# A change to a kernel

A Trainium2 kernel in raw Bass. Each change is traced through the code before it is run; then its result is given, and at the end why.

## The inputs

From the reference program:

~~~python
kernel_name = 'mk_conv_seq_d4_conv_nhwc768_r2_fec910'
~~~

The reference program's inputs, by name, type and shape:

~~~text
x: float32 [2, 64, 64, 384]
L0_conv_w1: float32 [2, 8, 48, 48]
L0_conv_b1: float32 [2, 8, 48]
L0_conv_w2: float32 [2, 8, 48, 48]
L0_conv_b2: float32 [2, 8, 48]
L1_conv_w1: float32 [2, 8, 48, 48]
L1_conv_b1: float32 [2, 8, 48]
L1_conv_w2: float32 [2, 8, 48, 48]
L1_conv_b2: float32 [2, 8, 48]
L2_conv_w1: float32 [8, 48, 48, 2]
L2_conv_b1: float32 [8, 48, 2]
L2_conv_w2: float32 [8, 48, 48, 2]
L2_conv_b2: float32 [8, 48, 2]
L3_conv_w1: float32 [2, 8, 48, 48]
L3_conv_b1: float32 [2, 8, 48]
L3_conv_w2: float32 [2, 8, 48, 48]
L3_conv_b2: float32 [2, 8, 48]
~~~

## The kernel

This version passes the check below. Parts that the changes do not touch are left out, as marked.

~~~python
import numpy as np
B, H, W, C = 2, 64, 64, 384
NB = 8
BS = C // NB
P = 128
NT = C // P
HP = H // 2
KW = W // 2 + 1
Q = 64
TOK = H * W
BANK = 512
BANKS = 8
ONE = BS
HALF = 64
MROWS = HALF + BS
LAMBDA = 0.01
S1_GROUP = 3
S1_UNITS = -(-HP // S1_GROUP)
T_GROUP = BANK // P
T1_UNITS = -(-KW // T_GROUP)
M_GROUP = BANK // H
M_SIZES = [M_GROUP, M_GROUP, 6, 6, 5]
STEPS = NB // 2 * len(M_SIZES)
TB = BS // NT
INV_UNITS = Q * H // BANK
S5_ORDER = [*range(1, INV_UNITS), 0]
TILE_PARTS = 4
PAIRS = -(-KW // 2)
EVEN = C // 2 + 1
MIDDLE = P // 2 + 1
PREP_OPERANDS, PREP_STEPS = 6, 10
VECTOR_DIFFS = 2
TAIL = 3 * INV_UNITS
def group(n, size, total):
    return n * size, min(size, total - n * size)
def forward_order():
    s1 = [[("S1", t, g) for g in range(S1_UNITS)] for t in range(NT)]
    t1 = [[("T1", t, g) for g in range(T1_UNITS)] for t in range(NT)]
    return s1[0] + s1[1] + t1[0] + s1[2] + t1[1] + t1[2]
def inverse_order():
    s5, t2, s6 = ([[(s, t, u) for u in units] for t in range(NT)]
                  for s, units in (("S5", S5_ORDER), ("T2", range(INV_UNITS)), ("S6", range(INV_UNITS))))
    return s5[0] + s5[1] + t2[0] + t2[1] + s6[0] + s5[2] + s6[1] + t2[2] + s6[2]
def step_of(n):
    g = n // (NB // 2)
    return n % (NB // 2), sum(M_SIZES[:g]), M_SIZES[g]
def s2_units(n):
    return -(-step_of(n)[2] // T_GROUP)
def s2_group(n, u):
    return group(u, -(-step_of(n)[2] // s2_units(n)), step_of(n)[2])
def conv_order():
    mid = []
    for n in range(STEPS + 2):
        if n < STEPS:
            mid += [("S2", n, u) for u in range(s2_units(n))]
        for lag, s in ((1, "S3"), (2, "S4")):
            if 0 <= n - lag < STEPS:
                mid += [(s, n - lag, 0), (s, n - lag, 1)]
    return forward_order() + mid + inverse_order()
def hartley_order():
    def cols(m):
        return range(group(m, 2, KW)[1])
    mid = [("F2", 0, k) for k in cols(0)] + [("CF", 0)]
    for m in range(PAIRS):
        mid += [("TJ", m, 0), ("TJ", m, 1)]
        if m + 1 < PAIRS:
            mid += [("F2", m + 1, k) for k in cols(m + 1)]
        mid += [("H1", m, 0), ("H1", m, 1)]
        if m + 1 < PAIRS:
            mid += [("CF", m + 1)]
        mid += [("H2", m)]
        if m > 0:
            mid += [("CI", m - 1, "even"), ("CI", m - 1, "odd")]
    mid += [("CI", PAIRS - 1, "even"), ("CI", PAIRS - 1, "odd")]
    return forward_order() + mid + inverse_order()
class Counts:
    VECTOR = {"S4", "T2", "S6", "CF", "H2", ("CI", "odd")}
    SCALAR = {"S1", "S2", "S3", "F2", "TJ", "H1", ("CI", "even"), "S5 of tile 2"}
    def __init__(self, order):
        self.order = order
        self.unit, self.by, self.emptied = {}, {}, {}
        self.bank, self.before, holds = {}, {}, {}
        skip = -len(order) % BANKS
        jump = order.index(("T1", 0, 0))
        for n, key in enumerate(order):
            b = (n if n < jump else n + skip) % BANKS
            self.bank[key], self.before[key] = b, holds.get(b)
            holds[b] = key
        self.vec = self.act = 0
        for n, key in enumerate(order):
            self.unit[key] = n
            kinds = {key[0], (key[0], key[-1]), f"{key[0]} of tile {key[1]}"}
            self.by[key] = ("vec" if kinds & self.VECTOR else "act" if kinds & self.SCALAR
                            else ("vec", "act")[key[2] % 2])
            if self.by[key] == "vec":
                self.vec += 1
                self.emptied[key] = self.vec
            else:
                self.act += 1
                self.emptied[key] = self.act
        self.fills = len(order)
def slots():
    return np.array([NT * m + t for t in range(NT) for m in range(TB)])
def constants():
    def cos(a, n):
        return np.cos(2 * np.pi * (a % n) / n).round(17) + 0.0
    def sin(a, n):
        a = a % n
        s = np.sin(2 * np.pi * a / n)
        return np.where((2 * a) % n == 0, 0.0, s)
# ... lines 111 to 142 left out
    odd = np.zeros(C, bool)
# ... lines 144 to 148 left out
    inv_c = np.zeros((2, HALF, NB // 2, C))
# ... lines 150 to 155 left out
def build(nc, x, consts, fwd_c_dram, inv_c_dram, conv_w3, conv_w4, conv_bias, l1_w3, l1_w3_bias, l1_q, l1_e, l1_t,
# ... lines 157 to 162 left out
    ALU = mybir.AluOpType
    ACT = mybir.ActivationFunctionType
    conv, dht = Counts(conv_order()), Counts(hartley_order())
    ctx = ExitStack()
    with ctx:
        def sb(name, shape):
            return ctx.enter_context(nc.sbuf_tensor(name, shape, F32))
        def sem(name):
            return ctx.enter_context(nc.semaphore(name))
        def dram(name, shape):
            return nc.dram_tensor(name, shape, F32, kind="Internal").ap()
# ... lines 174 to 176 left out
        l1_first = dram("l1_first", (MROWS, NB * MROWS))
        l1_second = dram("l1_second", (MROWS, NB * HALF))
        X = sb("X", [P, NT, HP, P])
        mid_at = nc.sbuf_base
        mid = sb("mid", [P, NB * HALF * KW])
        D = sb("D", [P, KW, C])
        ring = sb("ring", [P, 2 * P * KW])
        const = sb("const", [P, consts.shape[1]])
        Bpad = mid[:, 0:NB * HALF * KW].rearrange("p (k b s) -> p k b s", b=NB, s=HALF)
        Bpair = mid[:, 0:NB * HALF * KW].rearrange("p (k a n) -> p k a n", a=NB // 2, n=P)
        Bm = mid[:, 0:KW * C].rearrange("p (k c) -> p k c", c=C)
        tables = mid[:, KW * C:KW * C + (NT + NB // 2) * C]
        warm = sb("warm", [P, 2 + NT])
        def cst(name):
            at, n = const_at[name]
            return const[:, at:at + n]
        identity, dft_w, dft_h, dft_h_uv = (cst(n) for n in ("identity", "dft_w", "dft_h", "dft_h_uv"))
        def A(t):
            return ring[:, (t % 2) * P * KW:(t % 2 + 1) * P * KW].rearrange("p (r k) -> p r k", k=KW)
        def E(t):
            at = (t % 2) * P * HP
            return ring[:, at:at + P * HP].rearrange("p (r h) -> p r h", h=HP)
# ... lines 199 to 201 left out
        inv_w_parts = ctx.enter_context(nc.sbuf_tensor("inv_w_parts", [P, 2, 2, P], F32R))
        def G(t, part):
            return g_parts[part][:, (t % 2) * HP * P:(t % 2 + 1) * HP * P]
        def in_ring(sizes):
            at, views = 0, []
            for n in sizes:
                views.append(ring[:, at:at + n])
                at += n
            assert at <= 2 * P * KW
            return views
        W3, W4 = NB * MROWS, NB * 2 * BS
        modes0, modes1, hidden0, hidden1, clip0, clip1, w3, w4, bias = in_ring([2 * BANK] * 4 + [M_GROUP * BS] * 2 + [W3, W4, NB])
        modes, hidden, clip = (modes0, modes1), (hidden0, hidden1), (clip0, clip1)
        assert 4 * 2 * BANK + 2 * M_GROUP * BS >= P * KW
        w3 = w3.rearrange("p (b r) -> p b r", r=MROWS)
        w4 = w4.rearrange("p (b r) -> p b r", r=2 * BS)
        UV, J0, J1, pair0, pair1, hid0, hid1, shrunk0, shrunk1, clip_l1, w3_l1, w4_l1, flipped0, flipped1 = in_ring(
            [NT * P, NB * MROWS, NB * MROWS] + [BANK] * 7 + [NB * MROWS, NB * HALF, C, C])
        assert NT * P + 2 * NB * MROWS + 7 * BANK >= P * KW
        UV = UV.rearrange("p (t n) -> p t n", n=P)
        J = [v.rearrange("p (b r) -> p b r", r=MROWS) for v in (J0, J1)]
        pair, hid, shrunk, flipped = (pair0, pair1), (hid0, hid1), (shrunk0, shrunk1), (flipped0, flipped1)
        w3_l1 = w3_l1.rearrange("p (b r) -> p b r", r=MROWS)
        w4_l1 = w4_l1.rearrange("p (b r) -> p b r", r=HALF)
        fwd_c = tables[:, 0:NT * C].rearrange("p (t c) -> p t c", c=C)
        inv_c = tables[:, NT * C:].rearrange("p (g c) -> p g c", c=C)
        def tile_in_D(t):
            return Dflat[:, t * HP * P:(t + 1) * HP * P]
        def tile_in_X(t):
            return X[:, t].rearrange("p h c -> p (h c)")
        Dflat = D[:, :, :].rearrange("p k c -> p (k c)")
        Xflat = X[:, :, :, :].rearrange("p t h c -> p (t h c)")
        prep, prep_at, at = {}, {}, 0
# ... lines 235 to 240 left out
        def load_prep(eng, first, src, loaded):
            parts, n_rows, n = src.shape
            dst = Xflat[0:n_rows, prep_at[first]:prep_at[first] + parts * n]
            eng.dma_start(dst.rearrange("p (a c) -> p a c", c=n), src.rearrange("a p c -> p a c")).then_inc(loaded, 16)
        bank = [ctx.enter_context(nc.psum_tensor(f"bank{i}", [P, BANK], F32)) for i in range(BANKS)]
        filled = sem("filled")
        vec_emptied = sem("vec_emptied")
        act_emptied = sem("act_emptied")
        high_written = sem("high_written")
        matrix_high = sem("matrix_high")
        matrix_low = sem("matrix_low")
        clipped = sem("clipped")
        consts_loaded = sem("consts_loaded")
        prep_loaded = sem("prep_loaded")
        prep_t_loaded = sem("prep_t_loaded")
        prep_v_loaded = sem("prep_v_loaded")
        prep_v_step = sem("prep_v_step")
        prep_step = sem("prep_step")
# ... lines 259 to 262 left out
        tables_loaded = sem("tables_loaded")
# ... lines 264 to 280 left out
        def wait_stored(eng, t, results, differences):
            if results > 0:
                eng.wait_ge(stored[t], 16 * TILE_PARTS * results)
            if differences > 0:
                eng.wait_ge(difference_stored[t], 16 * differences)
        def part_rows(c):
            return slice(c * HP // TILE_PARTS, (c + 1) * HP // TILE_PARTS)
        def rows(a):
            return a.rearrange("(h p) c -> p h c", p=P)
        class Pass:
            def __init__(self, layer, plan, number, fills, vec, act, copies=None):
                self.t2_units = number * (NT * INV_UNITS)
                self.copies = copies
                self.layer, self.plan = layer, plan
                self.fills, self.vec, self.act = fills, vec + BANKS, act + 1
                self.scale_in = 1.0 if layer in (0, 1) else 0.5 / H
                self.scale_out = [1.0 / TOK, 2.0 / (B * TOK * C), 2.0 / H, 1.0 / H][layer]
                self.inv_h = cst("inv_h_dht" if layer == 1 else "inv_h")
                self.inv_w = inv_w_parts[:, 1 if layer == 1 else 0]
            def bank(self, key):
                return bank[self.plan.bank[key]]
            def fill_of(self, key):
                return self.fills + self.plan.unit[key] + 1
            def wait_filled(self, eng, key):
                eng.wait_ge(filled, self.fill_of(key))
            def wait_emptied(self, eng, *keys):
                for engine, emptied, before in (("vec", vec_emptied, self.vec), ("act", act_emptied, self.act)):
                    counts = [self.plan.emptied[key] for key in keys if self.plan.by[key] == engine]
                    if counts:
                        eng.wait_ge(emptied, before + max(counts))
            def wait_bank(self, pe, key, *others):
                before = self.plan.before[key]
                if before is None:
                    pe.wait_ge(vec_emptied, self.vec - BANKS + self.plan.bank[key] + 1)
                    self.wait_emptied(pe, *others)
                else:
                    self.wait_emptied(pe, *others, before)
            def wait_all(self, eng, stage, t):
                self.wait_emptied(eng, *[key for key in self.plan.order if key[:2] == (stage, t)])
        def pass_l0(i):
            return Pass(0, conv, i, i * conv.fills, i * conv.vec, i * conv.act, i * NT + NT)
        def pass_l1(i):
            return Pass(1, dht, i + 2, i * dht.fills + 2 * conv.fills, i * dht.vec + 2 * conv.vec,
                        i * dht.act + 2 * conv.act, i * NT + (B + 1) * NT)
        def pass_l23(i, layer):
            n = layer - 2
            return Pass(layer, conv, i * 2 + (4 + n), i * (2 * conv.fills) + (2 * conv.fills + 2 * dht.fills + n * conv.fills),
                        i * (2 * conv.vec) + (2 * conv.vec + 2 * dht.vec + n * conv.vec),
                        i * (2 * conv.act) + (2 * conv.act + 2 * dht.act + n * conv.act), i * NT + (2 * B + 1) * NT)
        def mlp_passes_before(i, layer):
            return i if layer == 0 else i * 2 + layer
        CLIPS = 2 * STEPS
        def clips_before(i, layer):
            if layer == 0:
                return i * CLIPS
            if layer == 1:
                return i * PAIRS + 2 * CLIPS
            return i * (2 * CLIPS) + (2 * PAIRS + layer * CLIPS)
        block = ctx.enter_context(nc.Block())
        @block.sync
        def _(sp):
            sp.dma_start(const[:, :], consts).then_inc(consts_loaded, 16)
            def load(src, t):
                dst = tile_in_D(t).rearrange("p (h c) -> p h c", c=P)
                for c, loaded in enumerate(x_loaded[t]):
                    h = part_rows(c) if t == 0 else slice(0, HP)
                    sp.dma_start(dst[:, h], rows(src)[:, h, t * P:(t + 1) * P]).then_inc(loaded, 16)
            def store_difference(n, t):
                sp.wait_ge(differed[t], TILE_PARTS * n)
                sp.dma_start(rows(second_in)[:, :, t * P:(t + 1) * P], X[:, t]).then_inc(difference_stored[t], 16)
            for i in range(B):
                if i > 0:
                    sp.wait_ge(filled, pass_l0(i).fills - TAIL)
                for t in range(NT):
                    load(x[i], t)
            sp.wait_ge(filled, pass_l1(0).fills - TAIL)
            for t in range(NT):
                wait_stored(sp, t, 1, 0)
                load(after_l0[0], t)
            def load_tables(p):
                sp.wait_ge(filled, p.fills)
                sp.dma_start(tables[:, 0:NT * C], fwd_c_dram).then_inc(tables_loaded, 16)
                sp.dma_start(tables[:, NT * C:], inv_c_dram).then_inc(tables_loaded, 16)
            load_tables(pass_l1(0))
            for t in range(NT - 1):
                store_difference(1, t)
            for t in range(NT):
                wait_stored(sp, t, B, 0)
            for i in range(B):
                p = pass_l1(i)
                if i > 0:
                    sp.wait_ge(filled, p.fills - TAIL)
                    for t in range(NT):
                        wait_stored(sp, t, B, 1)
                        load(second_in, t)
                    load_tables(p)
                p.wait_filled(sp, ("T1", 1, T1_UNITS - 1))
                image = after_l0[i].rearrange("(h w) c -> h w c", w=W)
                for m in range(PAIRS):
# ... lines 380 to 418 left out
            def free_tiles(results, differences):
                for t in range(NT):
                    wait_stored(pool, t, results, differences)
                    nc.gpsimd.memset(warm[:, 2 + t:3 + t], 0.0).then_inc(x_free[t], 1)
            def store_part(dst, t, c):
                h = part_rows(c)
                pool.dma_start(rows(dst)[:, h, t * P:(t + 1) * P], X[:, t, h]).then_inc(stored[t], 16)
            def store(p, dst, results, differences):
                for t in range(NT):
                    for c in range(TILE_PARTS):
                        p.wait_emptied(pool, ("S6", t, (c + 1) * INV_UNITS // TILE_PARTS - 1))
                        store_part(dst, t, c)
                free_tiles(results, differences)
# ... lines 432 to 444 left out
            def zero_pads(p):
                if p.fills > 0:
                    pool.wait_ge(filled, p.fills)
                nc.gpsimd.memset(Bpad[:, :, :, BS:], 0.0).then_inc(pads_zeroed, 1)
# ... lines 449 to 484 left out
        def _(pe):
# ... lines 486 to 501 left out
                def t1(t):
                    p.wait_all(pe, "S1", t)
                    for g in range(T1_UNITS):
                        key = ("T1", t, g)
                        p.wait_bank(pe, key)
                        k0, nk = group(g, T_GROUP, KW)
                        for k in range(nk):
                            mm = nc.tensor.transpose(p.bank(key)[:, k * P:(k + 1) * P], A(t)[:, :, k0 + k], identity)
                        mm.then_inc(filled, 1)
# ... lines 511 to 516 left out
            def inverse(p):
                def s5(t):
                    for u in S5_ORDER:
                        key = ("S5", t, u)
                        kws = [0, KW - 1, 1, 2, 3] if u == 0 else range(4 * u, 4 * u + 4)
                        steps = [n for n in range(STEPS) if n % (NB // 2) == NB // 2 - 1
                                 and step_of(n)[1] <= max(kws)]
                        p.wait_bank(pe, key, *([("S4", steps[-1], 1)] if t == 0 and p.layer != 1 else []))
                        at = 0
                        for k in kws:
                            rhs = p.inv_h[:, 2 * H:3 * H] if k in (0, KW - 1) else p.inv_h[:, 0:2 * H]
                            n = rhs.shape[1]
                            mm = nc.tensor.matmul(p.bank(key)[:, at:at + n], D[:, k, t * P:(t + 1) * P], rhs,
                                                  start=True, stop=True)
                            at += n
                        mm.then_inc(filled, 1)
                def t2(t):
                    p.wait_all(pe, "S5", t)
                    for u in range(INV_UNITS):
                        key = ("T2", t, u)
                        p.wait_bank(pe, key)
                        for k in range(T_GROUP):
                            mm = nc.tensor.transpose(p.bank(key)[:, k * P:(k + 1) * P], E(t)[:, :, u * T_GROUP + k],
                                                     identity)
                        mm.then_inc(filled, 1)
                def s6(t):
                    if t == 0:
                        pe.wait_ge(matrix_low, 2)
                    for u in range(INV_UNITS):
                        key = ("S6", t, u)
                        p.wait_bank(pe, key, ("T2", t, u))
                        products = ((0, 0), (1, 0), (0, 1))
                        for n, (matrix, g) in enumerate(products):
                            mm = nc.tensor.matmul(p.bank(key)[:, :], p.inv_w[:, matrix],
                                                  G(t, g)[:, u * BANK:(u + 1) * BANK],
                                                  start=n == 0, stop=n == len(products) - 1)
                        mm.then_inc(filled, 1)
                s5(0)
                s5(1)
                t2(0)
                t2(1)
                s6(0)
                s5(2)
                s6(1)
                t2(2)
                s6(2)
            def mlp(p, i):
                def s2(n):
                    a, k0, nk = step_of(n)
                    for u in range(s2_units(n)):
                        key = ("S2", n, u)
                        at, cols = s2_group(n, u)
                        units = sorted({(k0 + at) // T_GROUP, (k0 + at + cols - 1) // T_GROUP})
                        p.wait_bank(pe, key, *([("T1", NT - 1, g) for g in units] if a == 0 else []))
                        for k in range(cols):
                            mm = nc.tensor.matmul(p.bank(key)[:, k * P:(k + 1) * P], Bpair[:, k0 + at + k, a], dft_h,
                                                  start=True, stop=True)
                        mm.then_inc(filled, 1)
                def s3(n):
                    a, _, nk = step_of(n)
                    p.wait_emptied(pe, ("S2", n, s2_units(n) - 1))
                    for b in range(2):
                        key = ("S3", n, b)
                        p.wait_bank(pe, key)
                        nc.tensor.matmul(p.bank(key)[0:MROWS, 0:nk * H], w3[:, 2 * a + b],
                                         modes[n % 2][:, b * BANK:b * BANK + nk * H],
                                         start=True, stop=True).then_inc(filled, 1)
                def s4(n):
                    a, _, nk = step_of(n)
                    for b in range(2):
                        key = ("S4", n, b)
                        p.wait_bank(pe, key)
                        p.wait_emptied(pe, ("S3", n, b))
                        for k in range(-(-nk // 2)):
                            mm = nc.tensor.matmul(p.bank(key)[:, k * 2 * BS:(k + 1) * 2 * BS],
                                                  hidden[n % 2][0:MROWS, b * BANK + k * P:b * BANK + (k + 1) * P],
                                                  w4[0:MROWS, 2 * a + b], start=True, stop=True)
                        mm.then_inc(filled, 1)
# ... lines 595 to 605 left out
            def hartley(p, i):
                def f2(m):
                    k0, nk = group(m, 2, KW)
                    pe.wait_ge(folded, i * PAIRS + (m + 1))
                    for k in range(nk):
                        key = ("F2", m, k)
                        p.wait_bank(pe, key)
                        for t in range(NT):
                            mm = nc.tensor.matmul(p.bank(key)[:, t * P:(t + 1) * P], Bm[:, k0 + k, t * P:(t + 1) * P],
                                                  dft_h_uv, start=True, stop=True)
                        mm.then_inc(filled, 1)
                def cf(m):
                    key, nk = ("CF", m), group(m, 2, KW)[1]
                    p.wait_bank(pe, key)
                    p.wait_emptied(pe, ("F2", m, nk - 1))
                    for t in range(NT):
                        mm = nc.tensor.matmul(p.bank(key)[0:nk * H, 0:C], UV[:, t, 0:nk * H], fwd_c[:, t],
                                              start=t == 0, stop=t == NT - 1)
                    mm.then_inc(filled, 1)
                def tj(m):
                    p.wait_emptied(pe, ("CF", m))
                    pe.wait_ge(flipped_placed, i * PAIRS + (m + 1))
                    for half in range(2):
                        key = ("TJ", m, half)
                        p.wait_bank(pe, key)
                        for b in range(4):
                            mm = nc.tensor.transpose(p.bank(key)[0:MROWS, b * P:(b + 1) * P], J[m % 2][:, half * 4 + b],
                                                     identity)
                        mm.then_inc(filled, 1)
                def h1(m):
                    nk = group(m, 2, KW)[1]
                    for half in range(2):
                        key = ("H1", m, half)
                        p.wait_bank(pe, key)
                        p.wait_emptied(pe, ("TJ", m, half))
                        for b in range(4):
                            mm = nc.tensor.matmul(p.bank(key)[0:MROWS, b * P:b * P + nk * H],
                                                  w3_l1[0:MROWS, half * 4 + b], pair[half][0:MROWS, b * P:b * P + nk * H],
                                                  start=True, stop=True)
                        mm.then_inc(filled, 1)
                def h2(m):
                    key, nk = ("H2", m), group(m, 2, KW)[1]
                    p.wait_bank(pe, key)
                    p.wait_emptied(pe, ("H1", m, 1))
                    for b in range(NB):
                        row, g = b % 2 * HALF, b // 2
                        mm = nc.tensor.matmul(p.bank(key)[row:row + HALF, g * P:g * P + nk * H], w4_l1[0:MROWS, b],
                                              hid[b // 4][0:MROWS, b % 4 * P:b % 4 * P + nk * H],
                                              start=True, stop=True)
                    mm.then_inc(filled, 1)
                def ci(m):
                    p.wait_emptied(pe, ("H2", m))
                    n = group(m, 2, KW)[1] * H
                    for part, cols in (("even", slice(0, EVEN)), ("odd", slice(EVEN, C))):
                        key = ("CI", m, part)
                        p.wait_bank(pe, key)
                        for g in range(NB // 2):
                            mm = nc.tensor.matmul(p.bank(key)[0:n, 0:cols.stop - cols.start],
                                                  shrunk[m % 2][:, g * P:g * P + n], inv_c[:, g, cols],
                                                  start=g == 0, stop=g == NB // 2 - 1)
                        mm.then_inc(filled, 1)
                f2(0)
                pe.wait_ge(tables_loaded, i * 32 + 32)
                cf(0)
                pe.wait_ge(pads_written, i * 2 + 2)
                pe.wait_ge(l1_weights_loaded, i * 32 + 32)
                for m in range(PAIRS):
                    tj(m)
                    if m + 1 < PAIRS:
                        f2(m + 1)
                    h1(m)
                    if m + 1 < PAIRS:
                        cf(m + 1)
                    h2(m)
                    if m > 0:
                        ci(m - 1)
                ci(PAIRS - 1)
                p.wait_emptied(pe, ("CI", PAIRS - 1, "even"))
                p.wait_emptied(pe, ("CI", PAIRS - 1, "odd"))
            pe.wait_ge(prep_step, PREP_OPERANDS)
            for b in range(NB):
                mm = nc.tensor.matmul(bank[BANKS - 1][0:MROWS, b * BS:(b + 1) * BS],
                                      prep["q"][0:BS, b * MROWS:(b + 1) * MROWS], prep["e"][0:BS, b * BS:(b + 1) * BS],
                                      start=True, stop=True)
            mm.then_inc(prep_product, 1)
            pe.wait_ge(consts_loaded, 16)
            with pe.Fori(0, B) as i:
# ... lines 693 to 696 left out
            def joined(t, c, n, loads):
                pe.wait_ge(mixed[t], (n - 1) * len(x_loaded[t]) + c + 1)
                pe.wait_ge(x_loaded[t][c], loads)
            with pe.Fori(0, B) as i:
# ... lines 701 to 709 left out
                p = pass_l23(i, 3)
                forward(p, lambda t, c: None)
                mlp(p, i)
                inverse(p)
        def empty_forward(p, eng, me, copy, emptied, between=None):
            for key in p.plan.order:
                if key[0] not in ("S1", "T1") or p.plan.by[key] != me:
                    continue
                stage, t, g = key
                p.wait_filled(eng, key)
                if stage == "S1":
                    h0, nh = group(g, S1_GROUP, HP)
                    dst = A(t)[:, :, :].rearrange("p (a h) k -> p h a k", h=HP)[:, h0:h0 + nh]
                    src = p.bank(key)[:, 0:nh * 4 * KW].rearrange("p (h a k) -> p h a k", a=4, k=KW)
                else:
                    k0, nk = group(g, T_GROUP, KW)
                    if p.layer == 1:
                        dst = Bm[:, k0:k0 + nk, t * P:(t + 1) * P]
                        src = p.bank(key)[:, 0:nk * P].rearrange("p (k c) -> p k c", c=P)
                    else:
                        dst = Bpad[:, k0:k0 + nk, :, t * TB:(t + 1) * TB]
                        src = p.bank(key)[:, 0:nk * P].rearrange("p (k b c) -> p k b c", b=NB, c=TB)
                copy(dst, src).then_inc(emptied, 1)
                if between is not None:
                    between(key)
        def empty_inverse(p, eng, me, copy, emptied):
            for key in p.plan.order:
                if key[0] not in ("S5", "T2", "S6") or (p.plan.by[key] != me and key[0] != "T2"):
                    continue
                stage, t, u = key
                p.wait_filled(eng, key)
                if stage == "S5":
                    dst = E(t).rearrange("p (j q) h -> p q j h", j=2)[:, 8 * u:8 * u + 8]
                    copy(dst, p.bank(key)[:, :].rearrange("p (q j h) -> p q j h", j=2, h=HP)).then_inc(emptied, 1)
                elif stage == "T2":
                    high, low = (G(t, part)[:, u * BANK:(u + 1) * BANK] for part in range(2))
                    if me == "act":
                        copy(high, p.bank(key)[:, :]).then_inc(high_written, 1)
                    else:
                        eng.wait_ge(high_written, p.t2_units + (t * INV_UNITS + u + 1))
                        nc.vector.tensor_tensor(low, p.bank(key)[:, :], high, ALU.subtract).then_inc(emptied, 1)
                else:
                    rows4 = X[:, t, 4 * u:4 * u + 4].rearrange("p h c -> p (h c)")
                    nc.vector.scalar_tensor_tensor(out=rows4, in0=p.bank(key)[:, :], scalar=p.scale_out, in1=rows4,
                                                   op0=ALU.mult, op1=ALU.add).then_inc(emptied, 1)
        @block.scalar
        def _(act):
            def copy(dst, src):
                return nc.scalar.activation(dst, src, ACT.Copy)
# ... lines 759 to 771 left out
            def mlp(p, i):
                for n in range(STEPS + 1):
# ... lines 774 to 790 left out
                    if n > 0:
                        a, _, nk = step_of(n - 1)
                        for b in range(2):
                            key, lo, blk = ("S3", n - 1, b), b * BANK, 2 * a + b
                            p.wait_filled(act, key)
                            nc.scalar.activation(hidden[(n - 1) % 2][0:MROWS, lo:lo + nk * H],
                                                 p.bank(key)[0:MROWS, 0:nk * H], ACT.Relu,
                                                 bias=bias[0:MROWS, blk:blk + 1]).then_inc(act_emptied, 1)
            def hartley(p, i):
                def f2(m):
                    for k in range(group(m, 2, KW)[1]):
                        key = ("F2", m, k)
                        p.wait_filled(act, key)
                        cols = slice(k * H, (k + 1) * H)
                        src = p.bank(key)[:, 0:NT * P].rearrange("p (t a n) -> p t a n", a=2, n=H)
                        copy(UV[HALF:P, 0, cols], src[HALF:P, 0, 1]).then_inc(v_placed, 1)
                        copy(UV[0:HALF, 0, cols], src[0:HALF, 0, 0])
                        copy(UV[:, 1, cols], src[:, 1, 0])
                        copy(UV[:, 2, cols], src[:, 2, 1])
                        act.wait_ge(v_placed, i * KW + (2 * m + k + 1))
                        copy(UV[HALF:MIDDLE, 0, cols], src[HALF:MIDDLE, 0, 0]).then_inc(act_emptied, 1)
                def ci(m):
                    key = ("CI", m, "even")
                    p.wait_filled(act, key)
                    k0, nk = group(m, 2, KW)
                    for k in range(nk):
                        src, dst = p.bank(key)[k * H:(k + 1) * H, 0:EVEN], D[0:H, k0 + k]
                        copy(dst[:, 0:MIDDLE], src[:, 0:MIDDLE])
                        copy(dst[:, P:2 * P], src[:, MIDDLE:])
                        copy(dst[:, P - 1:P - MIDDLE + 1:-1], src[:, 1:MIDDLE - 1])
                        last = copy(dst[:, C - 1:2 * P - 1:-1], src[:, MIDDLE:])
                    last.then_inc(act_emptied, 1)
                f2(0)
                for m in range(PAIRS):
# ... lines 825 to 867 left out
        def _(vec):
            def copy(dst, src):
                return nc.vector.tensor_copy(dst, src)
            def clip_to(p, key, held, src, clips, done):
                p.wait_filled(vec, key)
                if done is not None:
                    vec.wait_ge(vec_emptied, p.vec + done)
                nc.vector.tensor_scalar(held, src, -LAMBDA, LAMBDA, ALU.max, ALU.min).then_inc(clipped, 1)
                vec.wait_ge(clipped, clips)
            def set_signs(p, i):
                vec.wait_ge(weights_loaded, mlp_passes_before(i, p.layer) * 48 + 48)
                for w, end in ((w3, P), (w4, MROWS)):
                    nc.vector.tensor_scalar(w[HALF:end, :, 0:BS], w[HALF:end, :, 0:BS], -1.0, None,
                                            ALU.mult).then_inc(weights_signed, 1)
            def copy_residual(p, t, frees, loads, mixes):
                vec.wait_ge(x_free[t], frees)
                for loaded in x_loaded[t]:
                    vec.wait_ge(loaded, loads)
                if mixes:
                    vec.wait_ge(mixed[t], mixes * len(x_loaded[t]))
                nc.vector.tensor_copy(tile_in_X(t), tile_in_D(t)).then_inc(residual, 1)
            def mlp(p, i, copy_input=None):
# ... lines 890 to 896 left out
                for n in range(STEPS):
                    a, k0, nk = step_of(n)
                    pairs = -(-nk // 2)
                    for b in range(2):
                        key = ("S4", n, b)
                        cols = pairs * 2 * BS
                        src, held = p.bank(key)[:, 0:cols], clip[b][:, 0:cols]
                        clip_to(p, key, held, src, clips + (2 * n + b + 1),
                                p.plan.emptied[("S4", n - 1, b)] if n else None)
                        src, held = (v.rearrange("p (k a t c) -> p k a t c", a=2, t=NT, c=TB) for v in (src, held))
                        for part in range(2):
                            half, n_of_part = slice(part * H, (part + 1) * H), (nk + 1 - part) // 2
                            for ri in range(2):
                                dst = Dtiles[ri * H:(ri + 1) * H, k0 + part:k0 + nk:2, :, 2 * a + b]
                                moved = nc.vector.tensor_tensor(dst, src[half, 0:n_of_part, ri], held[half, 0:n_of_part, ri],
                                                                ALU.subtract)
                        moved.then_inc(vec_emptied, 1)
            def fold(p, i, m):
                k0, nk = group(m, 2, KW)
                p.wait_emptied(vec, ("T1", NT - 1, (k0 + nk - 1) // T_GROUP))
                b = Bm[:, k0:k0 + nk]
                ranges = ((b[:, :, 1:P - MIDDLE + 1], b[:, :, P - 1:MIDDLE - 1:-1]),
                          (b[:, :, P:2 * P], b[:, :, C - 1:2 * P - 1:-1]))
                for low, high in ranges:
                    nc.vector.tensor_tensor(high, low, high, ALU.subtract).then_inc(subtracted, 1)
                vec.wait_ge(subtracted, i * (2 * PAIRS) + (2 * m + 2))
                for low, high in ranges:
                    last = nc.vector.scalar_tensor_tensor(out=low, in0=low, scalar=2.0, in1=high,
                                                          op0=ALU.mult, op1=ALU.subtract)
                last.then_inc(folded, 1)
            def hartley(p, i, copy_input):
                clips = clips_before(i, 1)
                p.wait_filled(vec, ("T1", NT - 1, T1_UNITS - 1))
                both = ring[:, NT * P:NT * P + 2 * NB * MROWS].rearrange("p (b r) -> p b r", r=MROWS)
                nc.vector.memset(both[:, :, ONE:ONE + 1], 1.0).then_inc(pads_written, 1)
                nc.vector.memset(both[:, :, ONE + 1:HALF], 0.0).then_inc(pads_written, 1)
                def cf(m):
                    key, n = ("CF", m), group(m, 2, KW)[1] * H
                    p.wait_filled(vec, key)
                    copy(J[m % 2][0:n, :, 0:BS],
                         p.bank(key)[0:n, 0:C].rearrange("p (b c) -> p b c", c=BS)).then_inc(vec_emptied, 1)
                def ci(m):
                    key = ("CI", m, "odd")
                    p.wait_filled(vec, key)
                    k0, nk = group(m, 2, KW)
                    for k in range(nk):
                        src, dst = p.bank(key)[k * H:(k + 1) * H, 0:C - EVEN], D[H:P, k0 + k]
                        copy(dst[:, MIDDLE:P], src[:, 0:P - MIDDLE])
                        copy(dst[:, 2 * P:], src[:, P - MIDDLE:])
                        nc.vector.tensor_scalar(dst[:, P - MIDDLE:0:-1], src[:, 0:P - MIDDLE], -1.0, None, ALU.mult)
                        last = nc.vector.tensor_scalar(dst[:, 2 * P - 1:P - 1:-1], src[:, P - MIDDLE:], -1.0, None,
                                                       ALU.mult)
                    last.then_inc(vec_emptied, 1)
                cf(0)
                for t in range(NT):
                    copy_input(t)
                vec.wait_ge(residual, p.copies)
                for c in (0, MIDDLE - 1):
                    nc.vector.memset(D[H:P, :, c:c + 1], 0.0)
                for m in range(PAIRS):
                    if m + 1 < PAIRS:
                        cf(m + 1)
                    if m + 2 < PAIRS:
                        fold(p, i, m + 2)
                    key, n = ("H2", m), group(m, 2, KW)[1] * H
                    src, held, dst = (v.rearrange("p (g n) -> p g n", n=P)[:, :, 0:n]
                                      for v in (p.bank(key)[:, :], clip_l1, shrunk[m % 2]))
                    clip_to(p, key, held, src, clips + (m + 1), p.plan.emptied[("H2", m - 1)] if m else None)
                    nc.vector.tensor_tensor(dst, src, held, ALU.subtract).then_inc(vec_emptied, 1)
                    if m > 0:
                        ci(m - 1)
                ci(PAIRS - 1)
            def mix(n, last):
                for t in range(NT):
                    last.wait_emptied(vec, ("S6", t, INV_UNITS - 1))
                    for c, loaded in enumerate(x_loaded[t]):
                        vec.wait_ge(loaded, 16 * (B * n + 1))
# ... lines 974 to 977 left out
                for t in range(VECTOR_DIFFS):
                    vec.wait_ge(mixed[t], n * len(x_loaded[t]))
                    if n == 1:
                        vec.wait_ge(x_free[t], B + 1)
# ... lines 982 to 985 left out
            def step(ins):
                nonlocal steps
                steps += 1
                ins.then_inc(prep_step, 1)
            def after_steps():
                vec.wait_ge(prep_step, steps)
            def blocks(name, r):
                return prep[name].rearrange("p (b r) -> p b r", r=r)
# ... lines 994 to 1086 left out
def kernel(x, **weights):
# ... lines 1088 to 1096 left out
    parts, fwd_c, inv_c = constants()
    const_at, at = {}, 0
# ... lines 1099 to 1117 left out
    ins = [nc.dram_tensor(n, a.shape, mybir.dt.float32, kind="ExternalInput").ap() for n, a in arrays.items()]
    out = nc.dram_tensor("out", (B, TOK, C), mybir.dt.float32, kind="ExternalOutput").ap()
# ... lines 1120 to 1123 left out
~~~

## The check

Each version is built for the chip and then run in the instruction-level simulator with its race detector on. The run must end, and the outputs must be finite and agree with the reference within bounds. A version can fail by a data race, a semaphore race, a deadlock, NaN or inf, wrong values, a read of memory that it has not written, or a refusal by the build. The simulator fills memory that was never written with NaN and refuses most reads of bytes that still belong to an earlier tile.

## Change 1, to the kernel above

~~~diff
--- before.py
+++ after.py
@@ -70,12 +70,13 @@
             mid += [("CF", m + 1)]
         mid += [("H2", m)]
         if m > 0:
-            mid += [("CI", m - 1, "even"), ("CI", m - 1, "odd")]
-    mid += [("CI", PAIRS - 1, "even"), ("CI", PAIRS - 1, "odd")]
+            mid += [("CI", m - 1)]
+    mid += [("CI", PAIRS - 1)]
     return forward_order() + mid + inverse_order()
 class Counts:
-    VECTOR = {"S4", "T2", "S6", "CF", "H2", ("CI", "odd")}
-    SCALAR = {"S1", "S2", "S3", "F2", "TJ", "H1", ("CI", "even"), "S5 of tile 2"}
+    VECTOR = {"S4", "T2", "S6", "CF", "H2"}
+    SCALAR = {"S1", "S2", "S3", "F2", "TJ", "H1", "S5 of tile 2"}
+    BOTH = {"CI"}
     def __init__(self, order):
         self.order = order
         self.unit, self.by, self.emptied = {}, {}, {}
@@ -89,15 +90,15 @@
         self.vec = self.act = 0
         for n, key in enumerate(order):
             self.unit[key] = n
-            kinds = {key[0], (key[0], key[-1]), f"{key[0]} of tile {key[1]}"}
-            self.by[key] = ("vec" if kinds & self.VECTOR else "act" if kinds & self.SCALAR
-                            else ("vec", "act")[key[2] % 2])
-            if self.by[key] == "vec":
+            kinds = {key[0], f"{key[0]} of tile {key[1]}"}
+            self.by[key] = (("vec", "act") if kinds & self.BOTH else ("vec",) if kinds & self.VECTOR
+                            else ("act",) if kinds & self.SCALAR else (("vec", "act")[key[2] % 2],))
+            if "vec" in self.by[key]:
                 self.vec += 1
-                self.emptied[key] = self.vec
-            else:
+                self.emptied[key, "vec"] = self.vec
+            if "act" in self.by[key]:
                 self.act += 1
-                self.emptied[key] = self.act
+                self.emptied[key, "act"] = self.act
         self.fills = len(order)
 def slots():
     return np.array([NT * m + t for t in range(NT) for m in range(TB)])
@@ -180,12 +181,13 @@
         mid_at = nc.sbuf_base
         mid = sb("mid", [P, NB * HALF * KW])
         D = sb("D", [P, KW, C])
+        ring_at = nc.sbuf_base
         ring = sb("ring", [P, 2 * P * KW])
         const = sb("const", [P, consts.shape[1]])
         Bpad = mid[:, 0:NB * HALF * KW].rearrange("p (k b s) -> p k b s", b=NB, s=HALF)
         Bpair = mid[:, 0:NB * HALF * KW].rearrange("p (k a n) -> p k a n", a=NB // 2, n=P)
         Bm = mid[:, 0:KW * C].rearrange("p (k c) -> p k c", c=C)
-        tables = mid[:, KW * C:KW * C + (NT + NB // 2) * C]
+        tables = mid[:, KW * C:KW * C + (NT + NB) * C]
         warm = sb("warm", [P, 2 + NT])
         def cst(name):
             at, n = const_at[name]
@@ -215,16 +217,26 @@
         assert 4 * 2 * BANK + 2 * M_GROUP * BS >= P * KW
         w3 = w3.rearrange("p (b r) -> p b r", r=MROWS)
         w4 = w4.rearrange("p (b r) -> p b r", r=2 * BS)
-        UV, J0, J1, pair0, pair1, hid0, hid1, shrunk0, shrunk1, clip_l1, w3_l1, w4_l1, flipped0, flipped1 = in_ring(
-            [NT * P, NB * MROWS, NB * MROWS] + [BANK] * 7 + [NB * MROWS, NB * HALF, C, C])
+        UV, J0, J1, pair0, pair1, hid0, hid1, _, _, _, clip_l1, w3_l1, w4_l1, flipped0, flipped1 = in_ring(
+            [NT * P, NB * MROWS, NB * MROWS] + [BANK] * 8 + [NB * MROWS, NB * HALF, C, C])
         assert NT * P + 2 * NB * MROWS + 7 * BANK >= P * KW
         UV = UV.rearrange("p (t n) -> p t n", n=P)
         J = [v.rearrange("p (b r) -> p b r", r=MROWS) for v in (J0, J1)]
-        pair, hid, shrunk, flipped = (pair0, pair1), (hid0, hid1), (shrunk0, shrunk1), (flipped0, flipped1)
+        pair, hid, flipped = (pair0, pair1), (hid0, hid1), (flipped0, flipped1)
+        shrunk_at = ring_at + (NT * P + 2 * NB * MROWS + 4 * BANK) * 4
+        in_turns = [nc.alloc_sbuf_tensor_at(f"shrunk_{n}", [P, BANK], F32R, offset=shrunk_at + n * BANK * 4)
+                    for n in range(3)]
+        in_turns.append(ctx.enter_context(nc.sbuf_tensor("shrunk_3", [P, BANK], F32R)))
+        shrunk = (in_turns[0:2], in_turns[2:4])
         w3_l1 = w3_l1.rearrange("p (b r) -> p b r", r=MROWS)
         w4_l1 = w4_l1.rearrange("p (b r) -> p b r", r=HALF)
         fwd_c = tables[:, 0:NT * C].rearrange("p (t c) -> p t c", c=C)
-        inv_c = tables[:, NT * C:].rearrange("p (g c) -> p g c", c=C)
+        inv_c_at = mid_at + (KW + NT) * C * 4
+        inv_c_whole = tables[:, (NT + NB // 2) * C:]
+        inv_c_parts = [nc.alloc_sbuf_tensor_at(f"inv_c_{name}", [P, NB // 2 * C], F32R,
+                                               offset=inv_c_at + n * NB // 2 * C * 4)
+                       for n, name in enumerate(("high", "low"))]
+        inv_c = [v[:, :].rearrange("p (g c) -> p g c", c=C) for v in inv_c_parts]
         def tile_in_D(t):
             return Dflat[:, t * HP * P:(t + 1) * HP * P]
         def tile_in_X(t):
@@ -249,6 +261,10 @@
         high_written = sem("high_written")
         matrix_high = sem("matrix_high")
         matrix_low = sem("matrix_low")
+        whole_written = sem("whole_written")
+        shrunk_high = sem("shrunk_high")
+        inv_c_high = sem("inv_c_high")
+        inv_c_low = sem("inv_c_low")
         clipped = sem("clipped")
         consts_loaded = sem("consts_loaded")
         prep_loaded = sem("prep_loaded")
@@ -305,7 +321,7 @@
                 eng.wait_ge(filled, self.fill_of(key))
             def wait_emptied(self, eng, *keys):
                 for engine, emptied, before in (("vec", vec_emptied, self.vec), ("act", act_emptied, self.act)):
-                    counts = [self.plan.emptied[key] for key in keys if self.plan.by[key] == engine]
+                    counts = [self.plan.emptied[key, engine] for key in keys if engine in self.plan.by[key]]
                     if counts:
                         eng.wait_ge(emptied, before + max(counts))
             def wait_bank(self, pe, key, *others):
@@ -360,7 +376,7 @@
             def load_tables(p):
                 sp.wait_ge(filled, p.fills)
                 sp.dma_start(tables[:, 0:NT * C], fwd_c_dram).then_inc(tables_loaded, 16)
-                sp.dma_start(tables[:, NT * C:], inv_c_dram).then_inc(tables_loaded, 16)
+                sp.dma_start(inv_c_whole, inv_c_dram).then_inc(tables_loaded, 16)
             load_tables(pass_l1(0))
             for t in range(NT - 1):
                 store_difference(1, t)
@@ -654,16 +670,14 @@
                                               start=True, stop=True)
                     mm.then_inc(filled, 1)
                 def ci(m):
+                    key, n = ("CI", m), group(m, 2, KW)[1] * H
+                    p.wait_bank(pe, key)
                     p.wait_emptied(pe, ("H2", m))
-                    n = group(m, 2, KW)[1] * H
-                    for part, cols in (("even", slice(0, EVEN)), ("odd", slice(EVEN, C))):
-                        key = ("CI", m, part)
-                        p.wait_bank(pe, key)
-                        for g in range(NB // 2):
-                            mm = nc.tensor.matmul(p.bank(key)[0:n, 0:cols.stop - cols.start],
-                                                  shrunk[m % 2][:, g * P:g * P + n], inv_c[:, g, cols],
-                                                  start=g == 0, stop=g == NB // 2 - 1)
-                        mm.then_inc(filled, 1)
+                    products = [(g, a, b) for g in range(NB // 2) for a, b in ((0, 0), (1, 0), (0, 1))]
+                    for at, (g, a, b) in enumerate(products):
+                        mm = nc.tensor.matmul(p.bank(key)[0:n, 0:C], shrunk[m % 2][a][:, g * P:g * P + n],
+                                              inv_c[b][:, g], start=at == 0, stop=at == len(products) - 1)
+                    mm.then_inc(filled, 1)
                 f2(0)
                 pe.wait_ge(tables_loaded, i * 32 + 32)
                 cf(0)
@@ -677,11 +691,12 @@
                     if m + 1 < PAIRS:
                         cf(m + 1)
                     h2(m)
+                    if m == 1:
+                        pe.wait_ge(inv_c_low, i + 1)
                     if m > 0:
                         ci(m - 1)
                 ci(PAIRS - 1)
-                p.wait_emptied(pe, ("CI", PAIRS - 1, "even"))
-                p.wait_emptied(pe, ("CI", PAIRS - 1, "odd"))
+                p.wait_emptied(pe, ("CI", PAIRS - 1))
             pe.wait_ge(prep_step, PREP_OPERANDS)
             for b in range(NB):
                 mm = nc.tensor.matmul(bank[BANKS - 1][0:MROWS, b * BS:(b + 1) * BS],
@@ -713,7 +728,7 @@
                 inverse(p)
         def empty_forward(p, eng, me, copy, emptied, between=None):
             for key in p.plan.order:
-                if key[0] not in ("S1", "T1") or p.plan.by[key] != me:
+                if key[0] not in ("S1", "T1") or me not in p.plan.by[key]:
                     continue
                 stage, t, g = key
                 p.wait_filled(eng, key)
@@ -734,7 +749,7 @@
                     between(key)
         def empty_inverse(p, eng, me, copy, emptied):
             for key in p.plan.order:
-                if key[0] not in ("S5", "T2", "S6") or (p.plan.by[key] != me and key[0] != "T2"):
+                if key[0] not in ("S5", "T2", "S6") or (me not in p.plan.by[key] and key[0] != "T2"):
                     continue
                 stage, t, u = key
                 p.wait_filled(eng, key)
@@ -810,7 +825,7 @@
                         act.wait_ge(v_placed, i * KW + (2 * m + k + 1))
                         copy(UV[HALF:MIDDLE, 0, cols], src[HALF:MIDDLE, 0, 0]).then_inc(act_emptied, 1)
                 def ci(m):
-                    key = ("CI", m, "even")
+                    key = ("CI", m)
                     p.wait_filled(act, key)
                     k0, nk = group(m, 2, KW)
                     for k in range(nk):
@@ -902,7 +917,7 @@
                         cols = pairs * 2 * BS
                         src, held = p.bank(key)[:, 0:cols], clip[b][:, 0:cols]
                         clip_to(p, key, held, src, clips + (2 * n + b + 1),
-                                p.plan.emptied[("S4", n - 1, b)] if n else None)
+                                p.plan.emptied[("S4", n - 1, b), "vec"] if n else None)
                         src, held = (v.rearrange("p (k a t c) -> p k a t c", a=2, t=NT, c=TB) for v in (src, held))
                         for part in range(2):
                             half, n_of_part = slice(part * H, (part + 1) * H), (nk + 1 - part) // 2
@@ -936,11 +951,11 @@
                     copy(J[m % 2][0:n, :, 0:BS],
                          p.bank(key)[0:n, 0:C].rearrange("p (b c) -> p b c", c=BS)).then_inc(vec_emptied, 1)
                 def ci(m):
-                    key = ("CI", m, "odd")
+                    key = ("CI", m)
                     p.wait_filled(vec, key)
                     k0, nk = group(m, 2, KW)
                     for k in range(nk):
-                        src, dst = p.bank(key)[k * H:(k + 1) * H, 0:C - EVEN], D[H:P, k0 + k]
+                        src, dst = p.bank(key)[k * H:(k + 1) * H, EVEN:C], D[H:P, k0 + k]
                         copy(dst[:, MIDDLE:P], src[:, 0:P - MIDDLE])
                         copy(dst[:, 2 * P:], src[:, P - MIDDLE:])
                         nc.vector.tensor_scalar(dst[:, P - MIDDLE:0:-1], src[:, 0:P - MIDDLE], -1.0, None, ALU.mult)
@@ -951,6 +966,11 @@
                 for t in range(NT):
                     copy_input(t)
                 vec.wait_ge(residual, p.copies)
+                vec.wait_ge(tables_loaded, i * 32 + 32)
+                copy(inv_c_parts[0][:, :], inv_c_whole).then_inc(inv_c_high, 1)
+                vec.wait_ge(inv_c_high, i + 1)
+                nc.vector.tensor_tensor(inv_c_parts[1][:, :], inv_c_whole, inv_c_parts[0][:, :],
+                                        ALU.subtract).then_inc(inv_c_low, 1)
                 for c in (0, MIDDLE - 1):
                     nc.vector.memset(D[H:P, :, c:c + 1], 0.0)
                 for m in range(PAIRS):
@@ -959,10 +979,14 @@
                     if m + 2 < PAIRS:
                         fold(p, i, m + 2)
                     key, n = ("H2", m), group(m, 2, KW)[1] * H
-                    src, held, dst = (v.rearrange("p (g n) -> p g n", n=P)[:, :, 0:n]
-                                      for v in (p.bank(key)[:, :], clip_l1, shrunk[m % 2]))
-                    clip_to(p, key, held, src, clips + (m + 1), p.plan.emptied[("H2", m - 1)] if m else None)
-                    nc.vector.tensor_tensor(dst, src, held, ALU.subtract).then_inc(vec_emptied, 1)
+                    src, held, high, low = (v.rearrange("p (g n) -> p g n", n=P)[:, :, 0:n] for v in
+                                            (p.bank(key)[:, :], clip_l1, *(v[:, :] for v in shrunk[m % 2])))
+                    clip_to(p, key, held, src, clips + (m + 1), p.plan.emptied[("H2", m - 1), "vec"] if m else None)
+                    nc.vector.tensor_tensor(held, src, held, ALU.subtract).then_inc(whole_written, 1)
+                    vec.wait_ge(whole_written, i * PAIRS + (m + 1))
+                    copy(high, held).then_inc(shrunk_high, 1)
+                    vec.wait_ge(shrunk_high, i * PAIRS + (m + 1))
+                    nc.vector.tensor_tensor(low, held, high, ALU.subtract).then_inc(vec_emptied, 1)
                     if m > 0:
                         ci(m - 1)
                 ci(PAIRS - 1)
~~~

### Trace

1. Hunks in order.
- `hartley_order`: one unit `("CI", m)` replaces two per pair. `Counts` gains `BOTH = {"CI"}`; `by` becomes a tuple and `emptied` is keyed by (key, engine).
- `ring_at` is recorded, and `tables` grows from 7*C to 11*C columns.
- Ring split: two `shrunk` views become three unnamed slots. Four F32R tensors `shrunk_0..3` appear, the last one newly allocated.
- `inv_c` becomes F32R high and low parts plus the fp32 `inv_c_whole`.
- Four semaphores are new: `whole_written`, `shrunk_high`, `inv_c_high`, `inv_c_low`.
- The table DMA, PE `ci` (12 matmuls into one bank), a PE wait on `inv_c_low`, and the key tests in the `empty_*` functions change.
- ScalarE and VectorE `ci` now read one bank. VectorE splits the inverse table and the shrunk values.

2. Do the counts still agree? PAIRS = 17. Before, 17 even units counted on act and 17 odd on vec. Now each CI counts once on each, so `dht.vec` and `dht.act` are unchanged and `dht.fills` falls by 17. PE `ci` increments `filled` once. VectorE increments in the order cf(m+1), H2(m), CI(m-1), as the plan does. Two-element keys never reach `key[2]`, because CI, CF and H2 all match a class first. The printed uses of `by` and `emptied` are converted. Parts of mlp are left out and are not guessed at.

3. Can bank rotation deadlock? A middle trip has nine units: TJ, TJ, F2, F2, H1, H1, CF, H2, CI. The holder eight units earlier is, for H2(m), CI(m-2); for CI(m-1), TJ(m,0); for CF(m+1), H2(m-1). VectorE handles CI(m-2) before cf(m+1) and H2(m). The skip still aligns the final S6 units with banks 0 to 7. No cycle shows in the printed loops; ScalarE's pair loop is left out.

4. Does `mid` hold the tables? It has 8*64*33 = 16896 floats, and 12672 + 4224 = 16896. fwd_c occupies 12672..13824, high 13824..15360 and low 15360..16896. `inv_c_whole` starts at 12672 + 7*384 = 15360, so it coincides with low. The byte offset of low is 8//2*384*4 = 6144 bytes, or 1536 floats, which matches. The subtraction into low is exactly in place, each element onto itself, after `vec.wait_ge(inv_c_high, i + 1)` has closed the copy's read.

5. Is `inv_c_whole` loaded before VectorE reads it? `vec.wait_ge(tables_loaded, i * 32 + 32)` requires both 16-counts, which the Trainium skill's DMA page calls the full increment. The load itself waits for `p.fills`, so the previous pass's products are finished. PE waits `inv_c_low >= i + 1` before ci(0), which covers the high part too. That wait cannot cycle: VectorE reaches the split after cf(0) and the residual copies, both needed before H2(0) already.

6. Ring layout: UV 384, J 2*896, pair and hid 4*512 end at 4224. Three slots end at 5760, clip_l1 at 6272, w3_l1 at 7168, w4_l1 at 7680 and the flipped pair at 8448. The ring is 2*128*33 = 8448, so the assertion holds with equality. `shrunk_at` is ring_at + 4224*4, matching the unnamed slots.
Without `const`, the printed SBUF tensors come to 12288 + 16896 + 12672 + 8448 + 5 + 512 floats, or 203284 bytes; `shrunk_3` adds 2048. The width of `const` is left out, so the total cannot be formed.

7. Are the high and low buffers safe across trips? Even m uses shrunk_0/1, odd m shrunk_2/3. VectorE writes for m only after H2(m) is filled. PE issued ci(m-2) before h2(m), and matmuls complete in order, so old reads are finished. At m=0, `whole_written >= 1` precedes the copy and `shrunk_high >= 1` the low subtraction. At i=1, m=16, both waits are for 34. `clip_l1` is overwritten next only after H2(m-1) is emptied, and that increment now sits on the last reader of `held`. PE waits for that same increment before CI(m). This closes.

8. Are the matmul operands legal and initialised? Both are F32R, 128 partitions deep. n is 128, or 64 for m=16; the output is 384 fp32, 1536 bytes, inside one bank. The group has 12 products, start at 0 and stop at 11, with no other group in the bank. H2 fills rows 0:64 and 64:128 in four groups, so every stationary value read was written. Dropping only low times low leaves a small error.

9. Do the output slices still match? EVEN = 193. VectorE reads columns 193:384, 191 wide: 63 go to 65:128 and 128 to 256:384, with the mirrors negated. ScalarE reads 0:193. Their destinations are rows 64:128 and 0:64 of D, which are disjoint.

10. What orders the two readers of the CI bank? Before, ScalarE waited on `("CI", m, "even")` and VectorE on `("CI", m, "odd")`, consecutive units in different banks. Now both execute `p.wait_filled(..., ("CI", m))` with the same count and read the same `p.bank(key)`. For k=0 both read partitions 0:64, quadrants 0 and 1; for k=1 both read 64:128. Only the columns differ.
ScalarE increments `act_emptied` after its last copy, and VectorE increments `vec_emptied` after its last operation. Neither waits for the other inside `ci`. PE's later wait on both protects refill only.

11. Could timing or another chain separate them? VectorE reaches ci(0) after splitting H2(1); ScalarE may reach it near the same time. At the last pair, both wait for the fill of CI(16), which starts them together unless one is behind. No edge forbids overlap on any of the 17 pairs. The Trainium skill's PSUM page states that ScalarE and VectorE reads on one bank and quadrant collide even at disjoint columns, with an error and wrong read data. By contrast, T2 is also read by both engines, but `high_written` orders VectorE's read behind ScalarE's.

12. Does the bank's next use add a second fault? `wait_bank` passes `before` to `wait_emptied`, which now waits for both engines' counts. PE therefore cannot write under either reader. The finding is confined to reader against reader.

13. Weighing: table aliasing, ring sizes, split semaphores, counts and group flags all close. One fault remains: unordered ScalarE and VectorE reads of one PSUM bank and the same quadrants in every CI unit. The forecast is a bank conflict reported in the first Hartley pass. The remaining doubt is whether the check reports a conflict of two reads; if it does not, the printed lines give no other failure.

Verdict before the run: it fails with a data race (chance of passing: 42 in 100).

### Result

The version failed with a data race.

~~~text
PsumBankConflict: PSUM bank conflict (core 0): DVE READ(bank3) and the earlier Activation READ(bank3) both use PSUM bank 3, partitions 0-31, and nothing orders them: the earlier instruction is Activation instruction #670 and engine DVE is only synchronized with Activation instructions through #666.
Prior Instruction I-8966 : ACT Activation out=[dt.float32@D_set+383:[[12672, 64], [-1, 128]]] in=[dt.float32@bank3_set+65:[[512, 64], [1, 128]], 0, 1, 0] func=ActivationFunctionType.Copy 
Current Instruction I-12641 : DVE TensorCopy wait:S[filled]>=R[DVE_tmp_12638] out=[dt.float32@D_set+811073:[[12672, 64], [1, 63]]] in=[dt.float32@bank3_set+193:[[512, 64], [1, 63]]] 
~~~

## Trying a fix

Step 10 found this fault. Activation #670 is the prior ScalarE `ci` read of bank3 from column 65; DVE reads from column 193 on the same partitions, synchronized only through #666. VectorE must wait for ScalarE's last copy, whose `act_emptied` increment already exists.

~~~diff
--- before.py
+++ after.py
@@ -954,4 +954,5 @@
                     key = ("CI", m)
                     p.wait_filled(vec, key)
+                    vec.wait_ge(act_emptied, p.act + p.plan.emptied[key, "act"])
                     k0, nk = group(m, 2, KW)
                     for k in range(nk):
~~~

The count is reached only when ScalarE's last copy of `CI(m)` completes, so all 17 pairs are ordered; no counter or buffer changes. The new risk is a cycle: ScalarE would have to need VectorE's later work first. Its plan order asks only for fills available before VectorE's `ci(m)`, but its pair loop is left out. Split values or accuracy could still hide a second fault; both look sound. Chance of passing: 87 in 100.

The patched version passed the check.

The pass confirms that ordering the two readers removes the conflict and that the added wait closes no cycle, which the forecast had left open; the patched version was not run on a chip. It cures the fault. It gives up all overlap inside a `CI` unit, also the harmless one between ScalarE's reads of rows 0:64 and VectorE's of 64:128. The merged unit and the high and low products stay.

## Why change 1 failed

The rule that decides the case stands in the Trainium skill's PSUM page: two engines on one bank and quadrant collide, even read against read and at disjoint columns. A shared wait on `filled` orders both readers behind PE, not behind each other. Before the change, separate banks for the even and odd units kept them apart.

On a chip, overlapping reads raise `PSUM_COLLISION` and mostly return wrong data, so a run would be harmed whenever the two overlap. No chip run is shown.

The trace in hindsight. Steps 10 and 11 decided it and hold. The result settles the doubt left in step 13: the check does report two reads, and does so at the first CI unit. Recounting the table layout (16896 floats), the ring (8448), the split semaphores (34 at i=1, m=16) and the slices (191 = 63 + 128) confirms those steps. The patched version's pass supports, in the simulator, the closings on aliasing, counts and deadlock. Step 3 left ScalarE's pair loop open and step 6 the width of `const`, both on omitted lines; the build and the passing run show that neither stopped it.

To carry over. When two PSUM units emptied by ScalarE and VectorE are merged into one bank, look for an edge that orders one reader behind the other, directly or through another engine. Disjoint columns and a shared wait on the fill do not separate them; only a different bank, a different quadrant or an ordering edge does.
